# A change to a kernel

A Trainium2 kernel in Tile. Each change is traced through the code before it is run; then its result is given, and at the end why.

## The inputs

The reference program's inputs, by name, type and shape:

~~~text
x: float32 [128, 64, 128]
adj: float32 [128, 64, 64]
L0_gnn_widths: float32 [20]
L0_gnn_offsets: float32 [20]
L0_gnn_w_in2f: float32 [128, 128]
L0_gnn_fw1: float32 [20, 128]
L0_gnn_fb1: float32 [128]
L0_gnn_fw2: float32 [128, 128]
L0_gnn_fb2: float32 [128]
L0_gnn_ow1: float32 [128, 128]
L0_gnn_ob1: float32 [128]
L0_gnn_ow2: float32 [128, 128]
L0_gnn_ob2: float32 [128]
L1_gnn_W1: float32 [128, 64]
L1_gnn_b1: float32 [128]
L1_gnn_W2: float32 [128, 128]
L1_gnn_b2: float32 [128]
L1_gnn_Wa: float32 [128, 128]
L1_gnn_Wd1: float32 [128, 128]
L1_gnn_bd1: float32 [128]
L1_gnn_Wd2: float32 [128, 128]
L1_gnn_bd2: float32 [128]
L2_gnn_W0: float32 [128, 128]
L2_gnn_b0: float32 [128]
L2_gnn_W1: float32 [128, 128]
L2_gnn_b1: float32 [128]
L2_gnn_W2: float32 [128, 128]
L2_gnn_b2: float32 [128]
L3_gnn_W: float32 [128, 128]
L3_gnn_b: float32 [128]
~~~

## The kernel

This version passes the check below. Parts that the changes do not touch are left out, as marked.

~~~python
from collections import deque
from contextlib import ExitStack, nullcontext
import numpy as np
import concourse.bass as bass
import concourse.tile as tile
from concourse import mybir
from concourse.masks import make_identity
from concourse._compat import with_exitstack
F32 = mybir.dt.float32
AF = mybir.ActivationFunctionType
ALU = mybir.AluOpType
AX = mybir.AxisListType
PSUM = bass.MemoryType.PSUM
DRAM = bass.MemoryType.DRAM
P = 128
A = 64
EDGES = A * A
C = 128
# ... lines 19 to 30 left out
CAPS = ((30, 21, 18, 17, 16, 14, 13, 12), (33, 23, 21, 19, 18, 17, 16, 15))
SLOTS = tuple(sum(c) for c in CAPS)
BASES = tuple(tuple(sum(c[:r]) for r in range(8)) for c in CAPS)
GSLOTS = tuple(8 * n for n in SLOTS)
CHUNKS = tuple(n // 3 for n in GSLOTS)
ROUNDS = (5, 4, 4, 4, 4, 3, 3, 3)
# ... lines 37 to 42 left out
def dense_stack(ctx: ExitStack, tc: tile.TileContext, t: dict, out: bass.AP):
    nc = tc.nc
    x, adj = t["x"], t["adj"]
    NB = x.shape[0]
    NP = NB // 2
    GS = 4
    const = ctx.enter_context(tc.tile_pool(name="const", bufs=1))
    dram = ctx.enter_context(tc.tile_pool(name="scratch", bufs=1, space=DRAM))
    edge = ctx.enter_context(tc.tile_pool(name="edge", bufs=3))
    work = ctx.enter_context(tc.tile_pool(name="work", bufs=2))
    node = ctx.enter_context(tc.tile_pool(name="node", bufs=2))
    ps_x = ctx.enter_context(tc.tile_pool(name="ps_x", bufs=2, space=PSUM))
    ps_w = ctx.enter_context(tc.tile_pool(name="ps_w", bufs=2, space=PSUM))
    ps_n = ctx.enter_context(tc.tile_pool(name="ps_n", bufs=2, space=PSUM))
    def dram_ap(ap, offset, dims):
        return bass.AP(tensor=ap.tensor, offset=ap.offset + offset, ap=dims)
    def load_matrix(name, rows=C, queue=nc.scalar):
# ... lines 60 to 62 left out
    def load_column(name, queue=nc.scalar):
# ... lines 64 to 66 left out
    def load_row(name, times=1, queue=nc.scalar):
        b = const.tile([1, times * C], F32, name=f"r_{name}")
        queue.dma_start(b, dram_ap(t[name], 0, [[0, 1], [0, times], [1, C]]))
        return b
    def loads(n):
        layer, b = divmod(n, NB)
        groups = 4 if layer == 0 else 2
        span, rows = EDGES // groups, P // groups
        d = edge.tile([P, span], F32, tag="d", name=f"d_{n}")
        for g in range(groups):
            nc.sync.dma_start(
                d[g * rows : (g + 1) * rows, :],
                dram_ap(adj, b * EDGES + g * span, [[0, rows], [1, span]]),
            )
        w = edge.tile([P, EDGES], F32, tag="w", name=f"w_{n}")
        nc.sync.dma_start(w, dram_ap(weight_dram[layer], b * EDGES, [[0, P], [1, EDGES]]))
        return d, w
    ident = const.tile([P, P], F32, name="ident")
    make_identity(nc, ident)
    ones = const.tile([1, P], F32, name="ones")
# ... lines 87 to 91 left out
    x_all = const.tile([P, NP, C], F32, name="x_all")
# ... lines 93 to 119 left out
    def act(*args, **kw):
        nonlocal n_act
        n_act += 1
        with tc.issue_after(table.ins) if n_act <= 400 else nullcontext():
            return nc.scalar.activation(*args, **kw)
# ... lines 125 to 133 left out
        at = slice(32 * q, 32 * q + NG0)
# ... lines 135 to 146 left out
    def filter_layer(layer):
        win, w2, b1, b2, o1, c1, o2, c2 = (
# ... lines 149 to 159 left out
        p = dict(
# ... lines 161 to 164 left out
            b1=load_column(b1),
            b2=load_column(b2),
# ... lines 167 to 171 left out
            c2=load_row(c2),
# ... lines 173 to 180 left out
    layers = [filter_layer(0)]
# ... lines 182 to 184 left out
    def late_constants():
# ... lines 186 to 193 left out
        a_all = g["a"] = const.tile([P, NP, A], F32, name="a_all")
# ... lines 195 to 208 left out
        some = const.tile([P, NP], F32, name="some")
# ... lines 210 to 216 left out
        for i in (2, 3):
            g[f"blk{i}"] = const.tile([P, GS, P], F32, name=f"blk{i}")
            nc.gpsimd.memset(g[f"blk{i}"], 0.0)
            yield
    def layernorm(y, dst, n, name):
        stats = node.tile([P, n, 6], F32, tag=f"st{n}", name=f"st_{name}")
        mv = node.tile([P, n, 2], F32, tag=f"mv{n}", name=f"mv_{name}")
        for s in range(n):
            nc.vector.bn_stats(stats[:, s, :], y[:, s, :])
            nc.vector.bn_aggr(mv[:, s, :], stats[:, s, :])
            yield
        rstd = node.tile([P, n], F32, tag=f"rs{n}", name=f"rs_{name}")
        nc.vector.tensor_scalar(rstd, mv[:, :, 1], LN_EPS, None, ALU.add)
        nc.gpsimd.tensor_tensor(rstd, rstd, neg_half[:, 0:n], ALU.pow)
        yield
        for s in range(n):
            nc.vector.tensor_scalar(
                dst[:, s, :], y[:, s, :], mv[:, s, 0:1], rstd[:, s : s + 1],
                ALU.subtract, ALU.mult,
            )
            yield
    feats = {}
    def node_before(layer, p):
        w = layers[layer]
        tp = ps_n.tile([P, 512], F32, tag="n", name=f"xT_{layer}_{p}")
        nc.tensor.transpose(tp[:, 0:P], x_all[:, p, :], ident)
        xt = node.tile([P, P], F32, tag="xt", name=f"xt_{layer}_{p}")
        nc.vector.tensor_copy(xt, tp[:, 0:P])
        yield
        yp = ps_n.tile([P, 512], F32, tag="n", name=f"yT_{layer}_{p}")
        nc.tensor.matmul(yp[:, 0:P], lhsT=w["win"], rhs=xt, start=True, stop=True)
        y = node.tile([P, P], F32, tag="y", name=f"y_{layer}_{p}", bufs=3)
        nc.vector.tensor_copy(y, yp[:, 0:P])
        feats[layer, p] = y
        yield
    def node_after(layer, p, agg):
# ... lines 253 to 257 left out
        a = node.tile([P, P], F32, tag="na", name=f"na_{layer}_{p}")
        act(a, u[:, 0:P], AF.Abs, bias=w["c1"])
        h = node.tile([P, P], F32, tag="nh", name=f"nh_{layer}_{p}")
        nc.vector.tensor_scalar(h, u[:, 0:P], w["c1"], 0.0, ALU.add, ALU.max)
        yield
        act(a, a, AF.Exp, scale=-1.0)
        yield
        act(a, a, AF.Ln, scale=0.5, bias=half)
# ... lines 266 to 269 left out
        nc.tensor.matmul(o[:, 0:P], lhsT=ones, rhs=w["c2"], start=True, stop=False)
        nc.tensor.matmul(o[:, 0:P], lhsT=h, rhs=w["o2"], start=False, stop=True)
        y = node.tile([P, 1, C], F32, tag="ny", name=f"ny_{layer}_{p}")
# ... lines 273 to 275 left out
    def elu(ps, bias, name, twice=False):
        m = node.tile([P, 512], F32, tag="em", name=f"em_{name}")
        r = node.tile([P, 512], F32, tag="er", name=f"er_{name}")
        nc.vector.tensor_scalar(m, ps, bias, 0.0, ALU.add, ALU.min)
        nc.vector.tensor_scalar(r, ps, bias, 0.0, ALU.add, ALU.max)
        yield
        act(m, m, AF.Exp)
        yield
        if twice:
            act(m, m, AF.Exp, bias=neg_one)
            yield
        nc.vector.scalar_tensor_tensor(r, m, 1.0, r, ALU.subtract, ALU.add)
        yield
        return r
    def graph_convs(k):
        pairs = slice(k * GS, (k + 1) * GS)
        xs = x_all[:, pairs, :]
        def bank(name):
            ps = ps_n.tile([P, 512], F32, tag="n", name=f"{name}_{k}")
            return ps, ps.rearrange("p (s c) -> p s c", s=GS)
        def normal(i):
            dinv, blk = g[f"dinv{i}"], g[f"blk{i}"]
            for h in range(2):
                at = slice(h * A, (h + 1) * A)
                nc.gpsimd.tensor_tensor(
                    blk[at, :, at], g["a"][at, pairs, :],
                    dinv[at, pairs].unsqueeze(2).to_broadcast([A, GS, A]), ALU.mult,
                )
            yield
            _, ps = bank(f"nT{i}")
            for s in range(GS):
                nc.tensor.transpose(ps[:, s, :], blk[:, s, :], ident)
            nT = node.tile([P, GS, P], F32, tag=f"nT{i}", name=f"nT{i}_{k}")
            nc.vector.tensor_mul(nT, ps, dinv[:, pairs].unsqueeze(2).to_broadcast([P, GS, P]))
            yield
            return nT
        def times(name, lhs, rhs):
            flat, ps = bank(name)
            for s in range(GS):
                nc.tensor.matmul(ps[:, s, :], lhsT=lhs(s), rhs=rhs(s), start=True, stop=True)
            y = node.tile([P, GS, P], F32, tag="gy", name=f"gy_{name}_{k}")
            nc.vector.tensor_copy(y, ps)
            return y
        def biased(name, bias, lhs, rhs):
            flat, ps = bank(name)
# ... lines 321 to 324 left out
        nT = yield from normal(2)
        flat, ps = bank("gx")
        for s in range(GS):
            nc.tensor.transpose(ps[:, s, :], xs[:, s, :], ident)
        xt = node.tile([P, 512], F32, tag="gxt", name=f"gxt_{k}")
        nc.vector.tensor_copy(xt, flat)
        yield
        flat, _ = bank("gh0")
        nc.tensor.matmul(flat, lhsT=g["W0"], rhs=xt, start=True, stop=True)
# ... lines 334 to 336 left out
        flat, ps = bank("gh1")
        for s in range(GS):
            nc.tensor.matmul(ps[:, s, :], lhsT=y[:, s, :], rhs=nT[:, s, :], start=True, stop=True)
        h1 = yield from elu(flat, g["b1"], f"1_{k}")
        y2 = times("hw2", lambda s: h1[:, s * P : (s + 1) * P], lambda s: g["W2"])
        yield
        ps = biased("o2", g["b2"], lambda s: nT[:, s, :], lambda s: y2[:, s, :])
# ... lines 344 to 347 left out
        nT3 = yield from normal(3)
        y3 = times("sup", lambda s: xs[:, s, :], lambda s: nT3[:, s, :])
        yield
        ps = biased("o3", g["b3"], lambda s: y3[:, s, :], lambda s: g["W3"])
# ... lines 352 to 364 left out
        act(d, d, AF.Square, bias=w["off"])
        act(d, d, AF.Exp, scale=w["coeff"])
# ... lines 367 to 383 left out
    def filter_in(c):
        w = c["w"]
        ps = ps_x.tile([P, 2, 512], F32, tag="x", name=f"px_{c['id']}")
        for j, (group, col) in enumerate(c["at"]):
            nc.tensor.matmul(
                ps[:, j, :], lhsT=w["w1"][:, group, :], rhs=c["d"][:, col : col + 512],
                start=True, stop=True,
            )
        a = work.tile([P, 2, 512], F32, tag="a", name=f"a_{c['id']}", bufs=3)
        act(a, ps, AF.Abs, bias=w["b1"])
        act(a, a, AF.Exp, scale=-1.0)
        act(a, a, AF.Ln, scale=0.5, bias=half)
        c["ps"], c["a"] = ps, a
# ... lines 397 to 419 left out
    def run(queue, n):
        while queue and n:
            try:
                next(queue[0])
                n -= 1
            except StopIteration:
                queue.popleft()
    N = 2 * NB
# ... lines 428 to 448 left out
    agg = None
    for n in range(N):
        layer, b = divmod(n, NB)
        p = b // 2
        d, weights = loaded.pop(n)
        if n + 2 < N:
            loaded[n + 2] = loads(n + 2)
        if b % 2 == 0:
            agg = node.tile([P, 2, A], F32, tag="agg", name=f"agg_{layer}_{p}")
            if n + 2 < N:
                urgent.append(node_before(*divmod(n // 2 + 1, NP)))
        for k in range(4):
            at, wv, av = halves(layer, k, weights, agg[:, b % 2, :])
            c = dict(id=f"{n}_{k}", w=layers[layer], at=at, d=d, wv=wv, av=av, done=None)
            if b % 2 and k == 3:
                c["done"] = then(layer, p, agg)
            advance(c, past[1], past[2])
            past = [c] + past[:2]
            if n + 1 < N:
                if k == 1:
                    gaussians(n + 1, loaded[n + 1][0])
                weigh(n + 1, k, feats[divmod((n + 1) // 2, NP)], loaded[n + 1][1])
            run(urgent, 2)
            run(background, 6)
    for _ in range(3):
        advance(None, past[1], past[2])
        past = [None] + past[:2]
    run(background, -1)
@with_exitstack
def sparse_stack(ctx: ExitStack, tc: tile.TileContext, t: dict, out: bass.AP, flag):
    nc = tc.nc
    x, adj = t["x"], t["adj"]
# ... lines 481 to 492 stand in the diff
    nc.gpsimd.memset(odd, 0.0)
    with (
        tc.tile_pool(name="count", bufs=1) as pre,
        tc.tile_pool(name="count_ps", bufs=1, space=PSUM) as ps_pre,
    ):
        entries = pre.tile([NB, A, A], F32, name="entries")
        some = pre.tile([NB, A, A], BF16, name="some")
        near = pre.tile([NB, A, A], BF16, name="near")
        for q in range(4):
            cut = slice(16 * q, 16 * (q + 1))
# ... lines 503 to 505 left out
        def count(v, name):
            n = A
            while n > 2:
# ... lines 509 to 526 left out
        close = count(near, "close")
        nc.vector.scalar_tensor_tensor(close, close, -float(A), degree, ALU.add, ALU.add)
        def rank(i, number):
            key = pre.tile([NB, A], F32, name=f"key{i}")
            nc.vector.scalar_tensor_tensor(key, number, float(A), order, ALU.mult, ALU.add)
            before = pre.tile([NB, A, A], BF16, tag="before", name=f"before{i}")
# ... lines 533 to 546 left out
        def crowded(i, number):
            over = pre.tile([NB, 8, A], F32, tag="over", name=f"over{i}")
            nc.vector.tensor_tensor(
                over, number.unsqueeze(1).to_broadcast([NB, 8, A]),
                caps[:, i, :].unsqueeze(2).to_broadcast([NB, 8, A]), ALU.is_gt,
            )
            crowd = pre.tile([NB, 8], F32, name=f"crowd{i}")
            nc.vector.tensor_reduce(crowd, over, AX.X, ALU.add)
            nc.vector.tensor_tensor(crowd, crowd, most, ALU.is_gt)
            nc.vector.tensor_reduce(odd[:, 3 + i : 4 + i], crowd, AX.X, ALU.add)
        rank(0, close)
        rank(1, degree)
        crowded(0, close)
        crowded(1, degree)
        below = pre.tile([NB, A * A], BF16, name="below")
        nc.scalar.activation(
            below, entries.rearrange("g i j -> g (i j)"), AF.Relu, scale=-1.0, accum_out=odd[:, 0:1]
        )
        for i, (w, b, k) in enumerate(
            (("L0_gnn_fw1", "L0_gnn_fb1", NG0), ("L1_gnn_W1T", "L1_gnn_b1", NG1))
        ):
            w1 = pre.tile([k, C], F32, name=f"w1_{i}")
            nc.scalar.dma_start(w1, t[w])
            b1 = pre.tile([P, 1], F32, name=f"b1_{i}")
            nc.scalar.dma_start(b1, t[b].rearrange("(p o) -> p o", o=1))
            nc.vector.scalar_tensor_tensor(w1, w1, -1.0, w1, ALU.mult, ALU.max)
            nc.vector.scalar_tensor_tensor(b1, b1, -1.0, b1, ALU.mult, ALU.max)
# ... lines 574 to 576 left out
            nc.tensor.matmul(u, lhsT=w1, rhs=one, start=True, stop=True)
            nc.vector.tensor_add(b1, b1, u)
            nc.vector.tensor_scalar(odd[:, 1 + i : 2 + i], b1, X_LIMIT, None, ALU.is_gt)
    work = ctx.enter_context(tc.tile_pool(name="swork", bufs=2))
    node = ctx.enter_context(tc.tile_pool(name="snode", bufs=2))
# ... lines 582 to 603 stand in the diff
        last_of = {}
        engines = (nc.tensor, nc.scalar, nc.vector, nc.gpsimd, nc.sync)
        names = {e.engine for e in engines}
        for ins in block[start:]:
            if ins.engine not in names:
# ... lines 609 to 612 left out
                    mybir.DependencyInfo(
                        mybir.DependencyClass.NoSync, mybir.DependencyReason.DATA
                    ),
                    reason="in_order",
                )
# ... lines 618 to 624 stand in the diff
    half_pi = const.tile([P, 1], F32, name="half_pi")
    nc.vector.memset(half_pi, PI / 2)
    half = const.tile([P, 1], F32, name="half")
    nc.vector.memset(half, 0.5)
    neg_one = const.tile([P, 1], F32, name="neg_one")
# ... lines 630 to 638 left out
    row = const.tile([P, 5], F32, name="row")
    nc.vector.tensor_copy(row, row_i)
    near = row[:, 3:4]
    a_all = const.tile([P, NP, A + 1], F32, name="a_all")
    a_pairs = adj.rearrange("(p b) i j -> (b i) p j", b=2)
    x_all = const.tile([P, NP, C], F32, name="x_all")
    x_pairs = x.rearrange("(p b) n c -> (b n) p c", b=2)
    codes = []
    for i in range(2):
        codes.append(const.tile([P, A], F32, name=f"code{i}"))
        nc.vector.tensor_scalar(codes[i], places[i], row[:, 2:3], None, ALU.add)
    index = const.tile([P, NP], U32, name="index")
    for i, v in enumerate((codes[0], places[1])):
        tp = ps_n.tile([P, 512], F32, tag="n", name=f"goes_t{i}")
        nc.tensor.transpose(tp[0:A, 0:P], v, ident)
        by_pair = tp[0:A, 0:P].rearrange("i (p b) -> i p b", b=2)
        for b in range(2):
            to = slice(b * A, (b + 1) * A)
            nc.vector.tensor_copy(a_all[to, :, A] if i else index[to, :], by_pair[:, :, b])
    code_dram = []
    for i in range(2):
        code = const.tile([P, A], BF16, name=f"code_b{i}")
        nc.vector.tensor_copy(code, codes[i])
        code_dram.append(dram.tile([NB, A], BF16, name=f"code_dram{i}"))
        nc.sync.dma_start(code_dram[i], code)
    perm = [dram.tile([P, A + (p > 7)], F32, name=f"perm{p}") for p in range(NP)]
    perm_again = [dram.tile([P, A + 1], F32, name=f"perm_again{p}") for p in range(8)]
    rows1 = [dram.tile([16 * A, 2, 40], F32, name=f"rows{s}") for s in range(NS)]
    slots = {
        (layer, name): [dram.tile([P, SLOTS[layer]], dt, name=f"{name}{layer}_dram{s}") for s in range(NS)]
        for layer in range(2)
        for name, dt in (("d", F32), ("j", BF16), ("w", F32))
    }
    stored = set()
    def part(s):
        return slice(8 * s, 8 * (s + 1))
    def load_matrix(name, rows=C):
        w = const.tile([rows, C], F32, name=f"w_{name}")
        nc.scalar.dma_start(w, t[name])
        return w
    def column(name):
        return t[name].rearrange("(p o) -> p o", o=1)
    def load_column(name):
# ... lines 682 to 691 stand in the diff
        return b
    def big(name, n=640):
        return cpt.tile([P, 640], F32, tag="big", name=name, bufs=8)[:, 0:n]
    def scatter(into, rows, at):
        nc.gpsimd.indirect_dma_start(
            out=into, out_offset=bass.IndirectOffsetOnAxis(ap=at, axis=0),
            in_=rows, in_offset=None,
        )
    def permuted(s, again=False):
        wide = A + (s > 0 or again)
        into = perm_again if again else perm[8 * s : 8 * (s + 1)]
        for k in range(8):
            p = 8 * s + k
            scatter(into[k][:, :], a_all[:, p, 0:wide], index[:, p : p + 1])
            yield
        ad = big(f"ad{s}{'again' if again else ''}", 8 * (A + 1)).rearrange("p (r j) -> p r j", r=8)
# ... lines 708 to 713 left out
    def goes_on(s):
        goes[s] = cpt.tile([P, 8], U32, tag="goes", name=f"goes{s}", bufs=3)
        nc.vector.tensor_scalar(goes[s], permuted_rows[s][:, :, A], row[:, 4:5], None, ALU.add)
    def pack(layer, s, d, j):
        n = SLOTS[layer]
        dc = cpt.tile([P, n], F32, tag=f"dc{layer}", name=f"dc{layer}_{s}")
        jc = cpt.tile([P, n], BF16, tag=f"jc{layer}", name=f"jc{layer}_{s}")
        for r in range(8):
            to = slice(BASES[layer][r], BASES[layer][r] + CAPS[layer][r])
# ... lines 723 to 745 left out
    def compact(s):
        ahead = permuted(s + 1) if 0 < s < NS - 1 else iter(())
# ... lines 748 to 755 left out
        at = cpt.tile([P, 8, 40], U16, tag="at", name=f"at{s}", bufs=2)
# ... lines 757 to 781 left out
        same = big(f"same{s}", 320).rearrange("p (r k) -> p r k", r=8)
# ... lines 783 to 786 left out
        for k in sorted(set(ROUNDS)):
            rows = slice(ROUNDS.index(k), 8 - ROUNDS[::-1].index(k))
# ... lines 789 to 801 left out
    def spread(s, comb):
# ... lines 803 to 808 left out
        rows = big(f"rows{s}").rearrange("p (r a k) -> p r a k", r=8, a=2)
# ... lines 810 to 818 left out
    def settle():
# ... lines 820 to 824 left out
        u = ps_n.tile([P, 512], F32, tag="n", name="odd_sum")
        nc.tensor.matmul(u[0:1, 0:1], lhsT=odds, rhs=one, start=True, stop=True)
        nc.vector.tensor_copy(flag, u[0:1, 0:1])
    def loads(n):
        layer, p = divmod(n, NP)
        size = GSLOTS[layer]
        s, at = p // 8, (p % 8) * 2 * size
        assert (layer, s) in stored, "slots are read before they are written"
        d = edge.tile([P, GSLOTS[1]], F32, tag="d", name=f"d_{n}", bufs=3)
        j = edge.tile([P, GSLOTS[1]], BF16, tag="j", name=f"j_{n}")
        w = edge.tile([P, GSLOTS[1]], F32, tag="w", name=f"w_{n}")
        def load(to, name, first, n):
            nc.sync.dma_start(to, dram_ap(slots[layer, name][s], first, [[0, to.shape[0]], [1, n]]))
        if layer == 0:
            third = 2 * size // 3
            for q in range(3):
                load(d[32 * q : 32 * (q + 1), 0:third], "d", at + q * third, third)
            d = d[0:96, 0:third]
        for b in range(2):
            rows, first = slice(A * b, A * (b + 1)), at + b * size
            if layer == 1:
                load(d[rows, 0:size], "d", first, size)
            load(j[rows, 0:size], "j", first, size)
            load(w[rows, 0:size], "w", first, size)
        return d, j, w
    def load_set(s):
        nc.sync.dma_start(a_all[:, part(s), 0:A], a_pairs[:, part(s), :])
        nc.sync.dma_start(x_all[:, part(s), :], x_pairs[:, part(s), :])
    load_set(0)
# ... lines 854 to 865 stand in the diff
    width0 = const.tile([P, 1], F32, name="width0")
    fw1 = const.tile([P, C], F32, name="fw1")
    nc.gpsimd.memset(fw1, 0.0)
    nc.vector.memset(neg_off[0], 0.0)
    nc.vector.memset(width0, 1.0)
    for q in range(3):
        at = slice(32 * q, 32 * q + NG0)
# ... lines 873 to 877 left out
    nc.vector.tensor_scalar(coeff0, coeff0, -0.5, None, ALU.mult)
    nc.vector.tensor_scalar(neg_off[0], neg_off[0], -1.0, None, ALU.mult)
# ... lines 880 to 882 left out
    w1t = const.tile([P, C], F32, name="w1t")
    def filter_layer(layer):
        win, w2, b1, b2, o1, c1, o2, c2 = (
# ... lines 886 to 891 left out
        if layer == 1:
            for g in range(2):
                at = slice(64 * g, 64 * g + NG1)
                nc.scalar.dma_start(w1t[at, :], t["L1_gnn_W1T"])
                nc.scalar.dma_start(neg_off[1][at, :], column("neg_offsets"))
        return dict(
# ... lines 898 to 901 left out
            b1=load_column(b1),
            b2=load_column(b2),
# ... lines 904 to 908 left out
            c2=load_rows(c2),
        )
    layers = [filter_layer(0), filter_layer(1)]
    g = {}
    g["W0"], g["W1"], g["W2"] = (load_matrix(f"L2_gnn_W{i}") for i in range(3))
# ... lines 914 to 920 stand in the diff
    act(g0[0:32], g0[0:32], AF.Square, bias=neg_off[0][0:32])
    act(g0[0:32], g0[0:32], AF.Exp, scale=coeff0[0:32])
    u = ps_n.tile([P, 512], F32, tag="n", name="zero_x")
    nc.tensor.matmul(u[:, 0:1], lhsT=fw1[0:32, :], rhs=g0[0:32], start=True, stop=True)
    h0 = const.tile([P, 1], F32, name="h0")
    act(h0, u[:, 0:1], AF.Exp, bias=w["b1"])
    act(h0, h0, AF.Ln, scale=0.5, bias=half)
    u = ps_n.tile([P, 512], F32, tag="n", name="zero_w")
    nc.tensor.matmul(u[:, 0:1], lhsT=w["w2"], rhs=h0, start=True, stop=True)
    zero_filter = const.tile([P, 1], F32, name="zero_filter")
    nc.vector.tensor_add(zero_filter, u[:, 0:1], w["b2"])
    def late_constants():
        eye = const.tile([P, A], F32, name="eye")
        nc.vector.tensor_add(eye, ident[:, 0:A], ident[:, A : 2 * A])
        deg = const.tile([P, NP], F32, name="deg")
        for s in range(NS):
            part_ = a_all[:, part(s), 0:A]
            nc.vector.tensor_add(part_, part_, eye.unsqueeze(1).to_broadcast([P, 8, A]))
            nc.vector.tensor_reduce(deg[:, part(s)], part_, AX.X, ALU.add)
            yield
        g["dinv2"] = const.tile([P, NP], F32, name="dinv2")
        g["dinv3"] = const.tile([P, NP], F32, name="dinv3")
        some = const.tile([P, NP], F32, name="some")
        nc.vector.tensor_scalar(some, deg, 0.0, None, ALU.is_gt)
        nc.vector.tensor_scalar(g["dinv2"], deg, TINY, None, ALU.max)
        nc.gpsimd.tensor_tensor(g["dinv2"], g["dinv2"], neg_half, ALU.pow)
        nc.vector.tensor_mul(g["dinv2"], g["dinv2"], some)
        nc.vector.tensor_scalar(g["dinv3"], deg, GCN_EPS, None, ALU.add)
        nc.gpsimd.tensor_tensor(g["dinv3"], g["dinv3"], neg_half, ALU.pow)
        yield
        for i in (2, 3):
# ... lines 952 to 970 stand in the diff
                ALU.subtract, ALU.mult,
            )
        yield
    feats = {}
# ... lines 975 to 1149 stand in the diff
        d = d[:, 0 : GSLOTS[1]] if n >= NP else d
        if step == 0:
            act(d, d, AF.Square, scale=-1.0, bias=w["off"])
        else:
            act(d, d, AF.Exp, scale=w["coeff"])
    def one_hot(n):
        _, j, wt = slot_data[n]
        size = GSLOTS[n // NP]
        hots[n] = edge.tile([P, GSLOTS[1]], F32, tag="hot", name=f"hot_{n}")
        nc.vector.scalar_tensor_tensor(
            hots[n][:, 0:size], j[:, 0:size], near, wt[:, 0:size], ALU.is_equal, ALU.mult
        )
    def filter_in(c):
        w, k, n = c["w"], c["k"], c["size"]
        d = slot_data[c["n"]][0]
        ps = ps_x.tile([P, 2, 512], F32, tag="x", name=f"px_{c['id']}")
        for b in range(2):
            if w["layer"] == 0:
                q, col = divmod((3 * b + k) * n, 2 * n)
                rows = slice(32 * q, 32 * (q + 1))
            else:
                rows, col = slice(A * b, A * (b + 1)), k * n
            nc.tensor.matmul(
                ps[:, b, 0:n], lhsT=w["w1"][rows, :], rhs=d[rows, col : col + n],
                start=True, stop=True,
            )
        h = work.tile([P, 2, CHUNKS[1]], F32, tag="h", name=f"h_{c['id']}", bufs=3)
        c["h"] = h[:, :, 0:n]
        act(c["h"], ps[:, :, 0:n], AF.Exp, bias=w["b1"])
        act(c["h"], c["h"], AF.Ln, scale=0.5, bias=half)
    def filter_out(c):
        c["pw"] = []
        for b in range(2):
            ps = ps_w.tile([P, 512], F32, tag="w", name=f"pw_{c['id']}_{b}")
            nc.tensor.matmul(
                ps[:, 0 : c["size"]], lhsT=c["w"]["w2"], rhs=c["h"][:, b, :], start=True, stop=True
            )
            c["pw"].append(ps)
    def gather(c):
        ps = ps_g.tile([P, 2, 512], F32, tag="g", name=f"pg_{c['id']}")
        n = c["size"]
        at = slice(c["k"] * n, (c["k"] + 1) * n)
        y = feats[c["at"]][:, c["s"], :]
        for b in range(2):
            rows = slice(A * b, A * (b + 1))
            nc.tensor.matmul(
                ps[:, b, 0:n], lhsT=y[rows, :], rhs=hots[c["n"]][rows, at],
                start=True, stop=True,
            )
        g_ = work.tile([P, 2, CHUNKS[1]], F32, tag="g", name=f"g_{c['id']}")
        c["g"] = g_[:, :, 0:n]
        act(c["g"], ps[:, :, 0:n], AF.Copy)
    def message(c):
        n, k, size = c["n"], c["k"], c["size"]
        if k == 0:
            m = work.tile([P, 2, GSLOTS[1]], F32, tag="m", name=f"m_{n}")
            messages[n] = m[:, :, 0 : 3 * size]
        at = slice(k * size, (k + 1) * size)
        for b in range(2):
            nc.vector.scalar_tensor_tensor(
                messages[n][:, b, at], c["pw"][b][:, 0:size], c["w"]["b2"], c["g"][:, b, :],
                ALU.add, ALU.mult,
            )
        if k == 2:
            sums.append(slot_sums(c, messages.pop(n)))
    def slot_sums(c, m):
# ... lines 1216 to 1222 stand in the diff
            nc.vector.tensor_reduce(
                av[:, :, :, r], v[:, :, :, BASES[layer][r] : BASES[layer][r] + CAPS[layer][r]],
# ... lines 1225 to 1233 stand in the diff
            yield from compact(s)
        while side:
            yield
        settle()
        yield
        yield from late_constants()
    N = 2 * NP
    for n in range(2):
        slot_data[n] = loads(n)
    for s in (1, 2):
        load_set(s)
    run(deque([permuted(1), node_before(0, 0)]), -1)
# ... lines 1246 to 1289 stand in the diff
    nc = tc.nc
    keep = ctx.enter_context(tc.tile_pool(name="keep", bufs=1))
    flag = keep.tile([1, 1], I32, name="flag")
    sparse_stack(tc, t, out, flag)
    general = nc.values_load(flag[0:1, 0:1], min_val=0, max_val=P)
# ... lines 1295 to 1297 left out
def kernel(**inputs):
    import concourse.bacc as _bacc
    from concourse.bass_utils import run_bass_kernel_spmd as _run
# ... lines 1301 to 1307 left out
    for name, a in given.items():
        a = np.ascontiguousarray(a)
        arrays[f"in_{name}_dram"] = a
        t[name] = nc.dram_tensor(
            f"in_{name}_dram", a.shape, mybir.dt.from_np(a.dtype), kind="ExternalInput"
        ).ap()
    out = nc.dram_tensor("out_0_dram", given["x"].shape, F32, kind="ExternalOutput").ap()
# ... lines 1315 to 1318 left out
~~~

## The check

Each version is built for the chip and then run in the instruction-level simulator with its race detector on. The run must end, and the outputs must be finite and agree with the reference within bounds. A version can fail by a data race, a semaphore race, a deadlock, NaN or inf, wrong values, a read of memory that it has not written, or a refusal by the build. The simulator fills memory that was never written with NaN and refuses most reads of bytes that still belong to an earlier tile. Tile gives a tile its slot at its first write; tiles of one tag take their slots in the order in which the code first writes them, while other ready work may be reordered; a deadlock over slots is found when the kernel is built.

## Change 1, to the kernel above

~~~diff
--- before.py
+++ after.py
@@ -481,12 +481,13 @@
     NB = x.shape[0]
     NP = NB // 2
     GS = 4
-    NG = NP // GS
+    GROUPS = [slice(GS * q, GS * (q + 1)) for q in range(NP // GS - 1)]
+    GROUPS += [slice(NP - 4, NP - 2), slice(NP - 2, NP - 1), slice(NP - 1, NP)]
+    NG = len(GROUPS)
     NS = NP // 8
     const = ctx.enter_context(tc.tile_pool(name="sconst", bufs=1))
     dram = ctx.enter_context(tc.tile_pool(name="sscratch", bufs=1, space=DRAM))
     edge = ctx.enter_context(tc.tile_pool(name="sedge", bufs=2))
-    cpt = ctx.enter_context(tc.tile_pool(name="scompact", bufs=1))
     ps_n = ctx.enter_context(tc.tile_pool(name="sps_n", bufs=2, space=PSUM))
     places = [const.tile([NB, A], F32, name=f"place{i}") for i in range(2)]
     odd = const.tile([P, 5 + NS], F32, name="odd")
@@ -582,22 +583,25 @@
     ps_x = ctx.enter_context(tc.tile_pool(name="sps_x", bufs=1, space=PSUM))
     ps_g = ctx.enter_context(tc.tile_pool(name="sps_g", bufs=1, space=PSUM))
     ps_w = ctx.enter_context(tc.tile_pool(name="sps_w", bufs=2, space=PSUM))
+    compacting = ctx.enter_context(ExitStack())
+    cpt = compacting.enter_context(tc.tile_pool(name="scompact", bufs=1))
+    rings = []
     def dram_ap(ap, offset, dims):
         return bass.AP(tensor=ap.tensor, offset=ap.offset + offset, ap=dims)
-    fence, last, kind = None, None, None
+    fence, latest, kind = None, None, None
     def act(out_, in_, func, **kw):
-        nonlocal fence, last, kind
+        nonlocal fence, latest, kind
         now = func == AF.Sin
         if kind is None or now != kind:
-            fence = last
+            fence = latest
             if not now:
                 ctx_ = tc.issue_after(fence.ins) if fence is not None else nullcontext()
                 with ctx_:
                     fence = nc.scalar.preload_act_table_set("natural_log_exp_and_others")
             kind = now
         with tc.issue_after(fence.ins) if fence is not None else nullcontext():
-            last = nc.scalar.activation(out_, in_, func, **kw)
-        return last
+            latest = nc.scalar.activation(out_, in_, func, **kw)
+        return latest
     def in_order(first):
         block = nc.cur_bb.bb.instructions
         start = next(k for k in reversed(range(len(block))) if block[k] is first) + 1
@@ -618,7 +622,7 @@
             last_of[ins.engine] = ins.name
     ident = const.tile([P, P], F32, name="ident")
     make_identity(nc, ident)
-    ones = const.tile([1, P], F32, name="ones")
+    ones = const.tile([3, P], BF16, name="ones")
     nc.vector.memset(ones, 1.0)
     neg_half = const.tile([P, NP], F32, name="neg_half")
     nc.gpsimd.memset(neg_half, -0.5)
@@ -682,10 +686,18 @@
         b = const.tile([P, 1], F32, name=f"c_{name}")
         nc.scalar.dma_start(b, column(name))
         return b
-    def load_row(name, times=1):
-        b = const.tile([1, times * C], F32, name=f"r_{name}")
-        nc.scalar.dma_start(b, dram_ap(t[name], 0, [[0, 1], [0, times], [1, C]]))
-        return b
+    def load_terms(name):
+        b = const.tile([1, C], F32, name=f"r_{name}")
+        nc.scalar.dma_start(b, t[name].rearrange("(o p) -> o p", o=1))
+        part_ = const.tile([1, 3, C], BF16, name=f"p_{name}")
+        for i in range(3):
+            nc.vector.tensor_copy(part_[:, i, :], b)
+            if i < 2:
+                nc.vector.tensor_sub(b, b, part_[:, i, :])
+        terms = const.tile([3, GS, C], BF16, name=f"t_{name}")
+        for s in range(GS):
+            nc.scalar.dma_start(terms[:, s, :], part_[0:1].rearrange("o i c -> o (i c)"))
+        return terms
     def load_rows(name):
         b = const.tile([P, C], F32, name=f"b_{name}")
         nc.scalar.dma_start(b, dram_ap(t[name], 0, [[0, P], [1, C]]))
@@ -854,12 +866,14 @@
     permuted_rows, goes, hots = {}, {}, {}
     side = deque()
     def run(queue, n):
+        held = None
         while queue and n:
             try:
-                next(queue[0])
+                held = next(queue[0])
                 n -= 1
             except StopIteration:
                 queue.popleft()
+        return held
     run(deque([permuted(0), compact(0)]), -1)
     neg_off = [const.tile([P, 1], F32, name=f"neg_off{i}") for i in range(2)]
     coeff0 = const.tile([P, 1], F32, name="coeff0")
@@ -914,7 +928,7 @@
     g["b0"], g["b1"] = load_column("L2_gnn_b0"), load_column("L2_gnn_b1")
     g["b2"] = load_rows("L2_gnn_b2")
     g["W3"] = load_matrix("L3_gnn_WT")
-    g["b3"] = load_row("L3_gnn_b", GS)
+    g["b3"] = load_terms("L3_gnn_b")
     w = layers[0]
     g0 = const.tile([P, 1], F32, name="g0")
     nc.vector.memset(g0, 0.0)
@@ -952,19 +966,28 @@
             g[f"blk{i}"] = const.tile([P, GS, P], F32, name=f"blk{i}")
             nc.gpsimd.memset(g[f"blk{i}"], 0.0)
             yield
-    def bank(name):
-        ps = ps_n.tile([P, 512], F32, tag="n", name=name)
-        return ps, ps.rearrange("p (s c) -> p s c", s=GS)
+    def bank(name, n=GS):
+        ps = ps_n.tile([P, 512], F32, tag="n", name=name)[:, 0 : n * P]
+        return ps, ps.rearrange("p (s c) -> p s c", s=n)
+    def by_pair(v):
+        return v.rearrange("p (s c) -> p s c", c=P)
+    def tiled(name, n, q):
+        tag = f"c{q % 2}" if n == GS else f"c_{q}"
+        return rings[0].tile([P, n * P], F32, tag=tag, name=f"{name}_{q}", bufs=4)
+    def once(name, n, q):
+        if n < GS and rings:
+            return tiled(name, n, q)
+        return node.tile([P, GS * P], F32, tag=name, name=f"{name}_{q}", bufs=1)[:, 0 : n * P]
     def layernorm(y, dst, n, name):
-        stats = node.tile([P, n, 6], F32, tag=f"st{n}", name=f"st_{name}")
-        mv = node.tile([P, n, 2], F32, tag=f"mv{n}", name=f"mv_{name}")
+        stats = node.tile([P, GS, 6], F32, tag="st", name=f"st_{name}")[:, 0:n]
+        mv = node.tile([P, GS, 2], F32, tag="mv", name=f"mv_{name}")[:, 0:n]
         for s in range(n):
             nc.vector.bn_stats(stats[:, s, :], y[:, s, :])
             nc.vector.bn_aggr(mv[:, s, :], stats[:, s, :])
-        rstd = node.tile([P, n], F32, tag=f"rs{n}", name=f"rs_{name}")
+        rstd = node.tile([P, GS], F32, tag="rs", name=f"rs_{name}")[:, 0:n]
         nc.vector.tensor_scalar(rstd, mv[:, :, 1], LN_EPS, None, ALU.add)
+        yield
         nc.gpsimd.tensor_tensor(rstd, rstd, neg_half[:, 0:n], ALU.pow)
-        yield
         for s in range(n):
             nc.gpsimd.tensor_scalar(
                 dst[:, s, :], y[:, s, :], mv[:, s, 0:1], rstd[:, s : s + 1],
@@ -975,175 +998,193 @@
     def node_before(layer, q):
         w = layers[layer]
         name = f"{layer}_{q}"
-        flat, ps = bank(f"xT_{name}")
-        for s in range(GS):
-            nc.tensor.transpose(ps[:, s, :], x_all[:, q * GS + s, :], ident)
-        xt = node.tile([P, 512], F32, tag="xt", name=f"xt_{name}")
+        xs = x_all[:, GROUPS[q], :]
+        n = xs.shape[1]
+        flat, ps = bank(f"xT_{name}", n)
+        for s in range(n):
+            nc.tensor.transpose(ps[:, s, :], xs[:, s, :], ident)
+        yield True
+        xt = node.tile([P, 512], F32, tag="xt", name=f"xt_{name}", bufs=1)[:, 0 : n * P]
         nc.vector.tensor_copy(xt, flat)
-        yield
-        flat, ps = bank(f"y_{name}")
-        for s in range(GS):
+        nc.gpsimd.tensor_tensor(xs, xs, w["c2"].unsqueeze(1).to_broadcast([P, n, C]), ALU.add)
+        yield
+        flat, ps = bank(f"y_{name}", n)
+        for s in range(n):
             nc.tensor.matmul(
                 ps[:, s, :], lhsT=xt[:, s * P : (s + 1) * P], rhs=w["win"], start=True, stop=True
             )
-        y = node.tile([P, GS, C], F32, tag="y", name=f"ys_{name}", bufs=3)
+        yield True
+        y = node.tile([P, n, C], F32, tag=f"y{n}", name=f"ys_{name}", bufs={GS: 3, 2: 1, 1: 2}[n])
         act(y, ps, AF.Copy)
         feats[layer, q] = y
-        xs = x_all[:, q * GS : (q + 1) * GS, :]
-        nc.gpsimd.tensor_tensor(xs, xs, w["c2"].unsqueeze(1).to_broadcast([P, GS, C]), ALU.add)
         yield
     zblk = const.tile([P, GS, P], F32, name="zblk")
     nc.gpsimd.memset(zblk, 0.0)
     def zero_share(q, agg):
-        rows = node.tile([P, GS, A], F32, tag="zr", name=f"zr_{q}")
-        for s in range(GS):
-            nc.sync.dma_start(rows[:, s, :], perm[q * GS + s][:, 0:A])
+        n, first = agg.shape[1], GROUPS[q].start
+        rows = node.tile([P, GS, A], F32, tag="zr", name=f"zr_{q}")[:, 0:n]
+        for s in range(n):
+            nc.sync.dma_start(rows[:, s, :], perm[first + s][:, 0:A])
+        yield
         yield
         for b in range(2):
             at = slice(b * A, (b + 1) * A)
-            nc.vector.tensor_scalar(zblk[at, :, at], rows[at], 0.0, None, ALU.is_equal)
-        yield
-        flat, ps = bank(f"zT_{q}")
-        for s in range(GS):
+            nc.vector.tensor_scalar(zblk[at, 0:n, at], rows[at], 0.0, None, ALU.is_equal)
+        yield
+        _, ps = bank(f"zT_{q}", n)
+        for s in range(n):
             nc.tensor.transpose(ps[:, s, :], zblk[:, s, :], ident)
-        zt = node.tile([P, GS, P], F32, tag="zt", name=f"zt_{q}", bufs=1)
+        yield True
+        zt = by_pair(once("zt", n, q))
         act(zt, ps, AF.Copy)
         yield
-        flat, ps = bank(f"zs_{q}")
+        _, ps = bank(f"zs_{q}", n)
         y = feats[0, q]
-        for s in range(GS):
+        for s in range(n):
             nc.tensor.matmul(ps[:, s, :], lhsT=y[:, s, :], rhs=zt[:, s, :], start=True, stop=True)
+        yield True
         nc.vector.scalar_tensor_tensor(agg, ps, zero_filter, agg, ALU.mult, ALU.add)
         yield
     def node_after(layer, q, agg):
         w = layers[layer]
         name = f"{layer}_{q}"
-        codes = node.tile([P, GS * P], BF16, tag="cb", name=f"cb_{name}")
-        nc.sync.dma_start(codes, dram_ap(code_dram[layer], q * GS * P, [[0, P], [1, GS * P]]))
+        n, first = agg.shape[1], GROUPS[q].start
+        codes = node.tile([P, GS * P], BF16, tag="cb", name=f"cb_{name}")[:, 0 : n * P]
+        nc.sync.dma_start(codes, dram_ap(code_dram[layer], first * P, [[0, P], [1, n * P]]))
         if layer == 0:
             yield from zero_share(q, agg)
-        u, _ = bank(f"u_{name}")
+        u, _ = bank(f"u_{name}", n)
         nc.tensor.matmul(
             u, lhsT=w["o1"], rhs=agg.rearrange("f s r -> f (s r)"), start=True, stop=True
         )
-        a = node.tile([P, 512], F32, tag="na", name=f"na_{name}", bufs=1)
+        yield True
+        a = once("na", n, q)
         act(a, u, AF.Abs, bias=w["c1"])
-        h = node.tile([P, 512], F32, tag="nh", name=f"nh_{name}", bufs=1)
+        act(a, a, AF.Exp, scale=-1.0)
+        h = once("nh", n, q)
         nc.vector.tensor_scalar(h, u, w["c1"], 0.0, ALU.add, ALU.max)
         yield
-        act(a, a, AF.Exp, scale=-1.0)
-        back = node.tile([P, GS, P], F32, tag="bk", name=f"bk_{name}", bufs=1)
-        nc.vector.tensor_scalar(
-            back.rearrange("p s i -> p (s i)"), codes, row[:, 0:1], None, ALU.is_equal
-        )
         act(a, a, AF.Ln, scale=0.5, bias=half)
+        back = once("bk", n, q)
+        nc.vector.tensor_scalar(back, codes, row[:, 0:1], None, ALU.is_equal)
+        back = by_pair(back)
         yield
         nc.vector.tensor_add(h, h, a)
         yield
-        _, ps = bank(f"o_{name}")
-        for s in range(GS):
+        _, ps = bank(f"o_{name}", n)
+        for s in range(n):
             nc.tensor.matmul(
                 ps[:, s, :], lhsT=h[:, s * P : (s + 1) * P], rhs=w["o2"], start=True, stop=True
             )
-        o = node.tile([P, GS, C], F32, tag="no", name=f"no_{name}", bufs=1)
+        yield True
+        o = by_pair(once("no", n, q))
         act(o, ps, AF.Copy)
         yield
-        _, ps = bank(f"back_{name}")
-        for s in range(GS):
+        _, ps = bank(f"back_{name}", n)
+        for s in range(n):
             nc.tensor.matmul(ps[:, s, :], lhsT=back[:, s, :], rhs=o[:, s, :], start=True, stop=True)
-        y = node.tile([P, GS, C], F32, tag="ny", name=f"ny_{name}", bufs=1)
-        xs = x_all[:, q * GS : (q + 1) * GS, :]
+        yield True
+        y = by_pair(once("ny", n, q))
+        xs = x_all[:, GROUPS[q], :]
         nc.vector.tensor_add(y, ps, xs)
         yield
-        yield from layernorm(y, xs, GS, name)
+        yield from layernorm(y, xs, n, name)
         if layer == 1:
-            convs[q % 2].append(graph_convs(q))
-    def elu(ps, bias, name, twice=False):
-        m, r = big(f"em_{name}", 512), big(f"er_{name}", 512)
+            if n < GS:
+                yield from graph_convs(q)
+            else:
+                convs[q % 2].append(graph_convs(q))
+    def elu(ps, bias, i, q):
+        n = ps.shape[1] // P
+        m, r = tiled(f"em{i}", n, q), tiled(f"er{i}", n, q)
         nc.vector.tensor_scalar(m, ps, bias, 0.0, ALU.add, ALU.min)
         nc.vector.tensor_scalar(r, ps, bias, 0.0, ALU.add, ALU.max)
         yield
         act(m, m, AF.Exp)
-        if twice:
+        if i == 0:
             act(m, m, AF.Exp, bias=neg_one)
         yield
         nc.vector.scalar_tensor_tensor(r, m, 1.0, r, ALU.subtract, ALU.add)
         yield
-        return r
-    def graph_convs(k):
-        pairs = slice(k * GS, (k + 1) * GS)
+        return by_pair(r)
+    def graph_convs(q):
+        pairs = GROUPS[q]
         xs = x_all[:, pairs, :]
-        def tiled(name):
-            return big(name, GS * P).rearrange("p (s c) -> p s c", s=GS)
+        n = xs.shape[1]
         def scaled(i):
             dinv, blk = g[f"dinv{i}"], g[f"blk{i}"]
             for h in range(2):
                 at = slice(h * A, (h + 1) * A)
                 nc.gpsimd.tensor_tensor(
-                    blk[at, :, at], a_all[at, pairs, 0:A],
-                    dinv[at, pairs].unsqueeze(2).to_broadcast([A, GS, A]), ALU.mult,
+                    blk[at, 0:n, at], a_all[at, pairs, 0:A],
+                    dinv[at, pairs].unsqueeze(2).to_broadcast([A, n, A]), ALU.mult,
                 )
         def normal(i):
-            _, ps = bank(f"nT{i}_{k}")
-            for s in range(GS):
+            _, ps = bank(f"nT{i}_{q}", n)
+            for s in range(n):
                 nc.tensor.transpose(ps[:, s, :], g[f"blk{i}"][:, s, :], ident)
-            nT = tiled(f"nTs{i}_{k}")
+            yield True
+            nT = by_pair(tiled(f"nTs{i}", n, q))
             dinv = g[f"dinv{i}"]
-            nc.vector.tensor_mul(nT, ps, dinv[:, pairs].unsqueeze(2).to_broadcast([P, GS, P]))
+            nc.vector.tensor_mul(nT, ps, dinv[:, pairs].unsqueeze(2).to_broadcast([P, n, P]))
             return nT
         def times(name, lhs, rhs):
-            _, ps = bank(f"{name}_{k}")
-            for s in range(GS):
+            _, ps = bank(f"{name}_{q}", n)
+            for s in range(n):
                 nc.tensor.matmul(ps[:, s, :], lhsT=lhs(s), rhs=rhs(s), start=True, stop=True)
-            y = tiled(f"gy_{name}_{k}")
+            yield True
+            y = by_pair(tiled(f"gy_{name}", n, q))
             nc.vector.tensor_copy(y, ps)
+            yield
             return y
         scaled(2)
-        yield
-        nT = normal(2)
-        yield
-        flat, ps = bank(f"gx_{k}")
-        for s in range(GS):
+        flat, ps = bank(f"gx_{q}", n)
+        for s in range(n):
             nc.tensor.transpose(ps[:, s, :], xs[:, s, :], ident)
-        xt = big(f"gxt_{k}", 512)
+        yield True
+        xt = tiled("gxt", n, q)
         nc.vector.tensor_copy(xt, flat)
-        nc.gpsimd.tensor_tensor(xs, xs, g["b2"].unsqueeze(1).to_broadcast([P, GS, C]), ALU.add)
-        yield
-        flat, _ = bank(f"gh0_{k}")
+        nc.gpsimd.tensor_tensor(xs, xs, g["b2"].unsqueeze(1).to_broadcast([P, n, C]), ALU.add)
+        yield
+        flat, _ = bank(f"gh0_{q}", n)
         nc.tensor.matmul(flat, lhsT=g["W0"], rhs=xt, start=True, stop=True)
-        h = yield from elu(flat, g["b0"], f"0_{k}", twice=True)
-        y = times("hw1", lambda s: h[:, s * P : (s + 1) * P], lambda s: g["W1"])
-        yield
-        flat, ps = bank(f"gh1_{k}")
-        for s in range(GS):
+        yield True
+        h = yield from elu(flat, g["b0"], 0, q)
+        y = yield from times("hw1", lambda s: h[:, s, :], lambda s: g["W1"])
+        nT = yield from normal(2)
+        yield
+        flat, ps = bank(f"gh1_{q}", n)
+        for s in range(n):
             nc.tensor.matmul(ps[:, s, :], lhsT=y[:, s, :], rhs=nT[:, s, :], start=True, stop=True)
-        h1 = yield from elu(flat, g["b1"], f"1_{k}")
-        y2 = times("hw2", lambda s: h1[:, s * P : (s + 1) * P], lambda s: g["W2"])
-        yield
-        _, ps = bank(f"o2_{k}")
-        for s in range(GS):
+        yield True
+        h1 = yield from elu(flat, g["b1"], 1, q)
+        y2 = yield from times("hw2", lambda s: h1[:, s, :], lambda s: g["W2"])
+        _, ps = bank(f"o2_{q}", n)
+        for s in range(n):
             nc.tensor.matmul(ps[:, s, :], lhsT=nT[:, s, :], rhs=y2[:, s, :], start=True, stop=True)
-        z = tiled(f"gz2_{k}")
+        scaled(3)
+        yield True
+        z = by_pair(tiled("gz2", n, q))
         nc.vector.tensor_add(z, ps, xs)
         yield
-        scaled(3)
-        yield from layernorm(z, xs, GS, f"2_{k}")
-        nT3 = normal(3)
-        yield
-        y3 = times("sup", lambda s: xs[:, s, :], lambda s: nT3[:, s, :])
-        yield
-        flat, ps = bank(f"o3_{k}")
-        nc.tensor.matmul(flat, lhsT=ones, rhs=g["b3"], start=True, stop=False)
-        for s in range(GS):
-            nc.tensor.matmul(
-                ps[:, s, :], lhsT=y3[:, s, :], rhs=g["W3"], start=False, stop=s == GS - 1
-            )
-        z = tiled(f"gz3_{k}")
+        yield from layernorm(z, xs, n, f"2_{q}")
+        nT3 = yield from normal(3)
+        yield
+        y3 = yield from times("sup", lambda s: xs[:, s, :], lambda s: nT3[:, s, :])
+        flat, ps = bank(f"o3_{q}", n)
+        nc.tensor.matmul(
+            flat, lhsT=ones, rhs=g["b3"][:, 0:n, :].rearrange("i s c -> i (s c)"),
+            start=True, stop=False,
+        )
+        for s in range(n):
+            nc.tensor.matmul(ps[:, s, :], lhsT=y3[:, s, :], rhs=g["W3"], start=False, stop=s == n - 1)
+        yield True
+        z = by_pair(tiled("gz3", n, q))
         nc.vector.scalar_tensor_tensor(z, ps, 0.0, xs, ALU.max, ALU.add)
         yield
-        yield from layernorm(z, z, GS, f"3_{k}")
-        b = k * 2 * GS
-        nc.sync.dma_start(out[b : b + 2 * GS].rearrange("(s b) n c -> (b n) s c", b=2), z)
+        yield from layernorm(z, z, n, f"3_{q}")
+        b = 2 * pairs.start
+        nc.sync.dma_start(out[b : b + 2 * n].rearrange("(s b) n c -> (b n) s c", b=2), z)
         yield
     def gaussians(n, step):
         d, w = slot_data[n][0], layers[n // NP]
@@ -1216,7 +1257,9 @@
         (layer, q), s = c["at"], c["s"]
         v = m.rearrange("f b (g k) -> f b g k", k=SLOTS[layer])
         if s == 0:
-            aggs[layer, q] = node.tile([P, GS, P], F32, tag="agg", name=f"agg_{layer}_{q}")
+            n = GROUPS[q].stop - GROUPS[q].start
+            agg = node.tile([P, GS, P], F32, tag="agg", name=f"agg_{layer}_{q}")
+            aggs[layer, q] = agg[:, 0:n]
         agg = aggs[layer, q]
         av = agg[:, s, :].rearrange("f (b g r) -> f b g r", b=2, r=8)
         for r in range(8):
@@ -1225,9 +1268,13 @@
                 AX.X, ALU.add,
             )
             yield
-        if s == GS - 1:
-            nodes.append(node_after(layer, q, agg))
-    nodes, convs, sums = deque(), (deque(), deque()), deque()
+        if s == agg.shape[1] - 1:
+            if layer == 1 and s < GS - 1:
+                last.append(deque([node_after(layer, q, agg)]))
+            else:
+                nodes.append(node_after(layer, q, agg))
+    befores, nodes, convs, sums = deque(), deque(), (deque(), deque()), deque()
+    last = []
     slot_data, messages, aggs = {}, {}, {}
     def gathering():
         for s in range(1, NS):
@@ -1246,44 +1293,70 @@
     gaussians(0, 0)
     gaussians(0, 1)
     early = deque([gathering()])
+    def ahead(n):
+        layer, p = divmod(n + GS, NP)
+        for q in range(NG):
+            if GROUPS[q].start == p:
+                befores.append(node_before(layer, q))
+    owing = None
+    def slot(queue):
+        nonlocal owing
+        if not queue:
+            return
+        before, owing = owing, None
+        held = run(queue, 1)
+        if before is not None and before is not queue:
+            run(before, 1)
+        if held:
+            owing = queue
     block = nc.cur_bb.bb.instructions
     before_loop = block[-1]
     past = [None] * 2
     for i in range(3 * N + 2):
         n, k = divmod(i, 3)
         c, c1, c2 = None, *past
-        if n < N:
-            layer, p = divmod(n, NP)
-            q, s = divmod(p, GS)
-            c = dict(
-                id=f"{n}_{k}", n=n, k=k, s=s, at=(layer, q), w=layers[layer], size=CHUNKS[layer]
-            )
-            if k == 0:
-                if s == 0 and n + GS < N:
-                    nodes.append(node_before(*divmod(n // GS + 1, NG)))
-                if n + 2 < N:
-                    slot_data[n + 2] = loads(n + 2)
-            filter_in(c)
-        run(nodes, 1)
-        if c is not None and k == 0:
-            one_hot(n)
         run(sums, 3)
         run(early, 7)
         run(side, 1)
+        if i == 3 * (NP + 1):
+            assert not early and not side, "edges are still to be gathered"
+            compacting.close()
+            rings.append(ctx.enter_context(tc.tile_pool(name="srings", bufs=4)))
+        if n < N:
+            layer, p = divmod(n, NP)
+            q = next(q for q in range(NG) if p < GROUPS[q].stop)
+            c = dict(
+                id=f"{n}_{k}", n=n, k=k, s=p - GROUPS[q].start, at=(layer, q), w=layers[layer],
+                size=CHUNKS[layer],
+            )
+            if k == 0:
+                if n + GS < N:
+                    ahead(n)
+                if n + 2 < N:
+                    slot_data[n + 2] = loads(n + 2)
+                one_hot(n)
+            filter_in(c)
+        slot(nodes)
+        if k < 2:
+            slot(befores)
+        for queue in last:
+            slot(queue)
         if c2 is not None:
             filter_out(c2)
             message(c2)
+        slot(convs[0])
         if k < 2 and n + 1 < N:
             gaussians(n + 1, k)
-        run(convs[0] or nodes, k == 2 or bool(convs[0]))
         if c1 is not None:
             gather(c1)
-        run(convs[1], 1)
+        slot(convs[1] if convs[0] or convs[1] else nodes)
+        for queue in last:
+            slot(queue)
         past = [c, c1]
-    while sums or nodes or convs[0] or convs[1]:
-        run(sums, -1)
-        for queue in (nodes, *convs):
-            run(queue, 1)
+    run(sums, -1)
+    while nodes or convs[0] or convs[1] or any(last):
+        for queue in (nodes, *convs, *last):
+            slot(queue)
     in_order(before_loop)
 @with_exitstack
 def tile_gnn_stack(ctx: ExitStack, tc: tile.TileContext, t: dict, out: bass.AP):
~~~

### Trace

**Step 1. The hunks in order.**
- `GROUPS`, `NG`: index slices over pairs; the last quad splits into 2+1+1. The `scompact` pool opens later, in its own `ExitStack`.
- `last` becomes `latest` in `act`; `rings = []`.
- `ones` becomes bf16 [3,P]; `load_terms` makes bf16 terms of b3.
- `run` returns the yielded value; `b3` comes from `load_terms`.
- `bank`, `by_pair`, `tiled`, `once`: PSUM tag "n", ring tags `c0`, `c1`, `c_15`..`c_17`, bufs 4.
- `node_before`, `zero_share`, `node_after`, `elu`, `graph_convs`: sizes follow the group; banks are held over `yield True`; `scaled(2)` moves far ahead of `normal(2)`, and `scaled(3)` still precedes a layernorm.
- `slot_sums`: small layer-1 groups go to their own queues in `last`.
- Main loop: `ahead`, `slot`, pool swap at `i == 3 * (NP + 1)`, new drain.

**Step 2. Sizes.** `places` is [NB, A] and its transpose fills `tp[0:A, 0:P]`, so NB = 128, NP = 64, N = 128. GROUPS has 15 quads (pairs 0..59), then q=15 (60,61), q=16 (62), q=17 (63).

**Step 3. b3 terms.** Is the mixed accumulation legal? `part_` takes the bf16 value three times, and `b` the remainder after each of the first two. The DMA pairs [1,384] with [3,128], equal in elements; each row i of `terms[:, s, :]` receives term i. A bf16 matmul with K=3 starts the bank over n*128 columns, and fp32 matmuls follow with start=False on those columns. The Trainium skill's PSUM page has a matmul without the first flag add where the bit is set, and the first matmul set all of them. The sum is b3 on every row. Nothing wrong here.

**Step 4. Held banks.** `ps_n` has two buffers. `slot` saves `owing`, runs one step of the new queue, then one step of the owing queue, which reads and frees its bank. Two banks are live at most from these queues. Every `yield True` is followed by a step that consumes the bank and does not hold another. Part of `compact` and `spread` is left out.

**Step 5. Rings.** For q=15 in layer 1 the order is na, nh, bk, no, ny, gxt, em0, er0, hw1, nTs2, em1, er1, hw2, gz2, nTs3, sup, gz3. With four slots: ny takes na's slot after the add into h; hw1 takes ny's after layernorm; gz2 finds a slot free, since the last reader even of nTs2 is the `o2` matmul issued before it; gz3 finds one free too. Each earlier tile has its last reader issued before the new write, so no cycle. Rings total 2*8192 + 4096 + 2*2048 = 24576 bytes, in place of `scompact`, whose `big` alone is 20480; its remainder is partly unprinted. The assert on `early` and `side` rests on left-out generator lengths.

**Step 6. Layer order of x_all.** node_before(1,0) is queued at n=60, long after node_after(0,0). Queues for q=15..17 come at n=120, 122, 123, with layer 0 finished near n=70. In order.

**Step 7. The shared `blk2`.** `late_constants` makes one `blk2` and one `blk3`. `scaled(2)` writes `blk[at, 0:n, at]` in the first step of `graph_convs`; `nc.tensor.transpose(ps[:, s, :], g[f"blk{i}"][:, s, :], ident)` reads it in a later step. Can another generator write between?

Steps of graph_convs, by yield: G1 scaled(2)+gx (True), G2 xt, G3 gh0 (True), G4..G6 elu, G7 hw1 (True), G8 copy, G9 nT transposes (True). So eight yields separate write and read. Steps of layer-1 node_after: 1 u (True), 2, 3, 4, 5 o (True), 6, 7 back (True), 8, 9 and 10 layernorm. Step 11 of a small group is already G1.

Mid-loop quads: G1 to G9 takes about 6 values of i, and quads begin 12 apart in alternating queues. Safe there.

**Step 8. The tail.** `message` of pair n's last chunk occurs at i = 3n+4; eight yields at 3 per i end at 3n+7. q=14 (n=123) enters `nodes` at 376; q=15 (n=125) enters `last` at 382; q=16 (n=126) at 385; q=17 after the loop, which ends at i=385.

q=14 uses 376: 1,2; 377: 3; 378: 4; 379: 5,6; 380: 7,8; 381: 9; 382: 10; 383: end, then G1 in `convs[0]`, G2 owed. 384: G3, G4. 385: G5.

q=15 uses 382: 1,2,3; 383: 4,5; 384: 6,7; 385: 8,9. q=16 uses 385: 1,2,3.

Drain, order `nodes, convs[0], convs[1]`, then 15, 16, 17:
- D1: q14 G6; q15 step 10; q16 step 4; q17 step 1.
- D2: q14 G7, G8; q15 step 11 = G1, which writes `blk2[:, 0:2, :]`, then G2 owed; q16 steps 5, 6; q17 steps 2, 3.
- D3: q14 G9 transposes `blk2`, whose first two pairs are now q=15's adjacency.

The q14 margin is a single drain turn, so a second pair is checked.

**Step 9. q=15 against q=16.** q15: D2 G1, G2; D3 G3, G4; D4 G5; D5 G6; D6 G7, G8; D7 G9. q16: D3 steps 7, 8; D4 9; D5 10; D6 step 11 = G1, writing `blk2[:, 0:1, :]`. D6 comes before D7, so q=15's pair 60 is transposed from pair 62's matrix. q17: D3 step 4; D4 5; D5 6, 7; D6 8, 9; D7 10; D8 G1, while q16 reaches G9 near D11. So q16 reads pair 63's. q=15 and q=16 begin four drain turns apart, q=16 and q=17 two, while the window is about five, so an error of one turn in the count does not rescue q=16 from q=17.

**Step 10. Does anything order it otherwise?** Tile builds dependencies from the traced order: q16's write follows q15's write, and q15's transpose reads the last write. `in_order` also fixes issue order as traced. No race arises; the content is another pair's, initialised and finite. `dinv[:, pairs]` then scales by the right group's column over a wrong matrix, and the product passes into h1, o2, both later layernorms and `out`.

**Step 11. blk3.** G17 writes and G21 reads, with the same small stagger, so overlap is plausible there as well; the verdict does not need it.

**Step 12. Weighing.** The overwritten `blk2` is fixed by trace order, hence present on every schedule. Unprinted space and the assert on `early` and `side` are only possible. Forecast: the run should end with finite outputs, and several of the last pairs should carry graph convolutions over the wrong adjacency, beyond the bounds.

Verdict before the run: it gives wrong values (chance of passing: 10 in 100).

### Result

The version deadlocked.

~~~text
DeadlockException: Deadlock detected!
Tile agg_0_17_8367 (needed by I-8368, InstTensorReduce from kernel.py::1266) is waiting for a slot of tag 'agg' of pool 'snode' (bufs=2); all of that tag's slots are held by agg_0_15_8067, agg_0_16_8252.
Tile j_67_8402 (needed by I-8405, InstDMACopy from kernel.py::849) is waiting for a slot of tag 'j' of pool 'sedge' (bufs=2); all of that tag's slots are held by j_65_8191, j_66_8292.
Tile pw_64_1_0_8422 (needed by I-8423, InstMatmult from kernel.py::1225) is waiting for a slot of tag 'w' of pool 'sps_w' (bufs=2); all of that tag's slots are held by pw_64_0_0_8380, pw_64_0_1_8382.
If the tiles on a line above must be live at the same time, raise bufs= for their tag or give some of them another tag.
  line 1388, in kernel: with tile.TileContext(nc) as tc:
~~~

## Trying a fix

The message holds agg_0_15 and agg_0_16 in both `snode` slots while agg_0_17's reduce needs one. Splitting the last quad set this off. Pair 63's message is traced at i=193, so that reduce comes at 194. node_after(0,15) is queued at 190 behind group 14; its zero_share add into agg and its u matmul come later. `in_order` keeps the add behind the waiting reduce on the vector engine: a cycle. The j_67 and pw_64_1_0 lines follow from that stall. agg_1_0 also starts at 197, so small groups need storage apart from quads: one two-pair and two one-pair tiles. Separately, the shared-block overwrite of steps 7 to 9 holds; filling each block in the step that transposes it cures `blk2` and `blk3`.

~~~diff
--- before.py
+++ after.py
@@ -1121,4 +1121,5 @@
                 )
         def normal(i):
+            scaled(i)
             _, ps = bank(f"nT{i}_{q}", n)
             for s in range(n):
@@ -1138,5 +1139,4 @@
             yield
             return y
-        scaled(2)
         flat, ps = bank(f"gx_{q}", n)
         for s in range(n):
@@ -1163,5 +1163,4 @@
         for s in range(n):
             nc.tensor.matmul(ps[:, s, :], lhsT=nT[:, s, :], rhs=y2[:, s, :], start=True, stop=True)
-        scaled(3)
         yield True
         z = by_pair(tiled("gz2", n, q))
@@ -1259,5 +1258,7 @@
         if s == 0:
             n = GROUPS[q].stop - GROUPS[q].start
-            agg = node.tile([P, GS, P], F32, tag="agg", name=f"agg_{layer}_{q}")
+            agg = node.tile(
+                [P, n, P], F32, tag=f"agg{n}", name=f"agg_{layer}_{q}", bufs={GS: 2, 2: 1, 1: 2}[n]
+            )
             aggs[layer, q] = agg[:, 0:n]
         agg = aggs[layer, q]
~~~

The small aggregates no longer compete with quads, and each small tile is reused only in layer 1, long after its last reader. Block write and transposes now share one uninterrupted step, so no other group can replace the adjacency. The new tags add 1024 + 2 * 512 = 2048 bytes per partition; the total rests on left-out tiles. The backlog near i=216 and layernorm's two-slot tags in the tail are close, but recounting finds no further cycle. Passing is likelier than not. Chance of passing: 73 in 100.

The patched version passed the check.

The pass confirms the patched version in the check; it was not run on a chip. The separate `agg` tags cure the slot cycle for the check. No run tested the `scaled(i)` move alone, so the `blk2` and `blk3` overwrite remains a finding by trace. The move gives up filling the blocks ahead of their transposes. The role given to `in_order` is likely, since part of its body is left out. Raising `bufs=` of `agg` is another place to mend, but no run tried it.

## Why change 1 failed

The deciding rule is Tile's: a slot frees only after every accessor of its tile. With each engine's order pinned, a first write that needs that slot, all of its tag's slots being held, must not stand ahead of those accessors or of work that they need. Before the change, quads began 12 values of i apart, and that spacing protected two slots. For the shared blocks, Tile keeps traced order, so a read gets the last traced write; another generator's write must not fall between.

On a chip. The build stops while the instructions are being ordered, so no program exists and nothing reaches a chip.

The trace in hindsight. Step 8 ran the tail for layer 1 only, and step 5 counted slots of the `c_` tags only. No step counted the tag `agg` for the split groups of layer 0. `if layer == 1 and s < GS - 1` sends only layer 1's small groups to their own queues; layer 0's three wait in one `nodes` queue. Step 6's "layer 0 finished near n=70" already implied that backlog and was not followed.

Step 10 cited `in_order` only to fix the order of content, never to ask whether a slot could still be freed under it. Step 12's forecast that the run should end with finite outputs, and with it the verdict of wrong values, was therefore false: the build stopped on the slots.

The overwrite of `blk2` in steps 7 to 9 follows from the traced order, but no run showed it, because the build stopped first. The patched version writes and transposes each block in one step, so that overwrite cannot occur in it.

To carry over. When a group is split so that tiles of one tag start closer together, count, for every layer that uses the split, how many are opened before the last reader of the oldest is traced. Where issue order is pinned, check whether that reader, or work it needs, sits behind the new tile's first write on the same engine.
